# A change to a kernel

A Trainium2 kernel in raw Bass. Each change is traced through the code before it is run; then its result is given, and at the end why.

## The inputs

From the reference program:

~~~python
kernel_name = 'mk_decoder_preln_d1_seqx_r4_38d478'
~~~

The reference program's inputs, by name, type and shape:

~~~text
x: float32 [4, 512, 512]
ctx_1024: float32 [4, 512, 256]
L0_attn_W_DKV_w: float32 [128, 512]
L0_attn_W_DKV_b: float32 [128]
L0_attn_W_UK_w: float32 [2048, 128]
L0_attn_W_UK_b: float32 [2048]
L0_attn_W_UV_w: float32 [2048, 128]
L0_attn_W_UV_b: float32 [2048]
L0_attn_W_KR_w: float32 [64, 128]
L0_attn_W_KR_b: float32 [64]
L0_attn_W_DQ_w: float32 [384, 512]
L0_attn_W_DQ_b: float32 [384]
L0_attn_W_UQ_w: float32 [2048, 384]
L0_attn_W_UQ_b: float32 [2048]
L0_attn_W_QR_w: float32 [64, 128]
L0_attn_W_QR_b: float32 [64]
L0_attn_W_O_w: float32 [512, 2048]
L0_attn_W_O_b: float32 [512]
L0_xattn_Wq: float32 [128, 256]
L0_xattn_bq: float32 [128]
L0_xattn_Wk: float32 [128, 256]
L0_xattn_bk: float32 [128]
L0_ffn_router_w: float32 [8, 512]
L0_ffn_wg: float32 [8, 512, 352]
L0_ffn_wu: float32 [8, 512, 352]
L0_ffn_wd: float32 [8, 352, 512]
L0_ffn_sg: float32 [512, 704]
L0_ffn_su: float32 [512, 704]
L0_ffn_sd: float32 [704, 512]
~~~

## The kernel

This version passes the check below. Parts that the changes do not touch are left out, as marked.

~~~python
from contextlib import ExitStack
import concourse.bass as bass
from concourse import mybir
from concourse.alu_op_type import AluOpType as ALU
ACT = mybir.ActivationFunctionType
AX = mybir.AxisListType
F32 = mybir.dt.float32
F32R = mybir.dt.float32r
U32 = mybir.dt.uint32
I32 = mybir.dt.int32
P = 128
B, S, D = 4, 512, 512
QT = S // P
TT = B * QT
KD = D // P
# ... lines 16 to 20 left out
E, EH, NSH = 8, 352, 2
NE = E + NSH
KH = 3
HW = [128, 128, EH - 256]
EW = KD * 2 * EH + KH * D
LEAST = 2
SLOT_TILES = 2 * TT + E * LEAST
# ... lines 28 to 37 left out
def decoder_kernel(nc, x, proj_w, proj_b, heads_w, uq_b, uv_b, o_b, ctx_t, qk_w, qk_b,
                   router_w, gate_up_w, down_w, out):
    xv = x.rearrange("(t p) d -> p t d", p=P)
    ov = out.rearrange("(t p) d -> p t d", p=P)
    sorted_dram = nc.dram_tensor("sorted_rows", [(LAPS - 1) * FILL * P, D], F32, kind="Internal").ap()
    routed_dram = sorted_dram
    with ExitStack() as life:
        def sb(name, shape, dt=F32, stack=life):
            return stack.enter_context(nc.sbuf_tensor(name, shape, dt))
        def sem(name):
            return life.enter_context(nc.semaphore(name))
        resid = sb("resid", [P, TT, D])
        ident = sb("ident", [P, P])
        zero_rows = sb("zero_rows", [P, D])
        stats = sb("stats", [P, 2, QT, 6])
        moments = sb("moments", [P, 2, QT, 2])
# ... lines 54 to 61 stand in the diff
        latents = ExitStack()
        ckvT = sb("ckvT", [P, 2, B * S], F32R, latents)
        ckv = sb("ckv", [P, B, 2, QT, KVC], F32R, latents)
        n_sb = sb("n_sb", [P, 2, 2, 2, D], F32R, latents)
        cqT = sb("cqT", [P, 2, KQ, B * S], F32R, latents)
        pack = sb("pack", [P, PACK], F32, latents)
        m_sb = sb("m_sb", [P, 2, 2, QC], F32R, latents)
        qb_now = sb("qb_now", [P, 2], F32, latents)
        uqb = sb("uqb", [P, H], F32, latents)
        uvb = sb("uvb", [P, H], F32, latents)
        ob_cols = sb("ob_cols", [P, KD], F32, latents)
        ob_wide = pack[:, 0:KD * P]
        ob_row = pack[:, KD * P:KD * P + D]
        early = ExitStack()
        projw_raw = sb("projw_raw", [P, KD, D], F32, early)
        projw = sb("projw", [P, 2, KD, D], F32R, early)
        projb = sb("projb", [P, 1 + KQ], F32, early)
        xnT1 = sb("xnT1", [P, 2, 2, KD, S], F32R, early)
        xn1 = sb("xn1", [P, QT, D], F32, early)
        early.close()
        mid = ExitStack()
        qT = sb("qT", [P, 2, 2, S], F32R, mid)
        probs = sb("probs", [P, QT, S], F32, mid)
        pT = sb("pT", [P, 2, 2, QT, S], F32R, mid)
        mixT = sb("mixT", [P, 2, 2, 2, S], F32R, mid)
        mid.close()
# ... lines 88 to 94 stand in the diff
        qkw_raw = sb("qkw_raw", [P, KC, 2 * P], F32, late)
        qkw = sb("qkw", [P, 2, KC, 2 * P], F32R, late)
        qkb = sb("qkb", [P, 2], F32, late)
        qk3 = sb("qk3", [P, 2, 2, S], F32R, late)
        probs3 = sb("probs3", [P, QT, S], F32, late)
        pT3 = sb("pT3", [P, 2, 2, QT, S], F32R, late)
        xnT3 = sb("xnT3", [P, 2, 2, KD, S], F32R, late)
# ... lines 102 to 115 stand in the diff
        picked = sb("picked", [P, 2, 2, D], F32, last)
        grid_i = sb("grid_i", [P, 2, TT, E], I32, last)
        (logit, gate, pick, pick0, pick1, expert_no, tile_floor, rank, sum_a,
         sum_b) = (sb(f"grid{i}", [P, TT, E], F32, last) for i in range(10))
        top = sb("top", [P, TT, 8], F32, last)
        topi = sb("topi", [P, TT, 8], U32, last)
        topf = sb("topf", [P, TT, 8], F32, last)
        col16 = sb("col16", [P, TT], F32, last)
        col16b = sb("col16b", [P, TT], F32, last)
        tiles_of = sb("tiles_of", [P, E], F32, last)
        ends_a = sb("ends_a", [P, E], F32, last)
        ends_b = sb("ends_b", [P, E], F32, last)
        first_f = sb("first_f", [P, E + 1], F32, last)
        first_i = sb("first_i", [P, E + 1], I32, last)
        base = sb("base", [P, E], F32, last)
        choice_gate = sb("choice_gate", [P, 2, TT], F32, last)
        choice_slot = sb("choice_slot", [P, 2, TT], F32, last)
        choice_row = sb("choice_row", [P, 2, TT], U32, last)
        last.close()
        bank = [life.enter_context(nc.psum_tensor(f"bank{i}", [P, D], F32)) for i in range(8)]
        def trio(stage):
            return sem(f"{stage}_product"), sem(f"{stage}_high"), sem(f"{stage}_split")
        projw_loaded = sem("projw_loaded")
        bias_loaded = sem("bias_loaded")
        x_loaded = [sem(f"x_loaded{b}") for b in range(B)]
        ident_zero = sem("ident_zero")
        ident_ready = sem("ident_ready")
        var_ready = sem("var_ready")
        rstd_ready = sem("rstd_ready")
        vec_step = sem("vec_step")
        pack_loaded = sem("pack_loaded")
        fold_product, fold_high, fold_split = trio("fold")
# ... lines 148 to 168 left out
        ctx_loaded = [sem("ctx_loaded0"), sem("ctx_loaded1")]
        mixw_high = sem("mixw_high")
        ctx_high = sem("ctx_high")
        ctx_split = sem("ctx_split")
        norm3_ready = sem("norm3_ready")
        mix_product, mix_high, mix_split = trio("mix")
        scores3_ready = sem("scores3_ready")
        negmax3_ready = sem("negmax3_ready")
        exp3_done = sem("exp3_done")
        rowinv3_ready = sem("rowinv3_ready")
        probs3_ready = sem("probs3_ready")
# ... lines 180 to 187 stand in the diff
        gate_exp = sem("gate_exp")
        grids_ready = sem("grids_ready")
        picks_ready = sem("picks_ready")
        ranks_ready = sem("ranks_ready")
        slots_ready = sem("slots_ready")
        zero_ready = sem("zero_ready")
        zeroed = sem("zeroed")
        scattered = sem("scattered")
        ew_loaded = sem("ew_loaded")
        ew_high = sem("ew_high")
        ew_split = sem("ew_split")
# ... lines 199 to 212 left out
        def mm3(pe, acc, lhs, rhs, first, final):
            pe.matmul(acc, lhs[1], rhs[0], start=first, stop=False)
            pe.matmul(acc, lhs[0], rhs[1], start=False, stop=False)
            return pe.matmul(acc, lhs[0], rhs[0], start=False, stop=final)
        def both(t, *index):
            return t[(slice(None), 0) + index], t[(slice(None), 1) + index]
        def f32(ap):
            return ap.bitcast(F32)
        ALL = slice(None)
# ... lines 222 to 260 left out
        def mixing(context, project, score, invert, turn, stats3, var3, center3, rows3, mix, add, var4, center4, rows4):
# ... lines 262 to 264 left out
            for s in range(QT):
                score(0, s)
                stats3(0, s)
                invert(0, s)
            var3(0)
            turn(0, 0)
            turn(0, 1)
            for s in range(QT):
                center3(0, s)
                if s < 2:
                    turn(0, 2 + s)
            for s in range(QT):
                rows3(0, s)
            for b in range(B):
                ahead, behind = b + 1 < B, b > 0
                if ahead:
                    project(b + 1)
# ... lines 282 to 298 stand in the diff
                if behind:
# ... lines 300 to 340 stand in the diff
        mix_no = {}
# ... lines 342 to 350 stand in the diff
            with eng.Fori(0, UNITS // LAP - 2) as lap:
                for u in range(LAP, 2 * LAP):
                    iteration(u, lap)
            for u in range(UNITS - LAP, UNITS + 3):
                iteration(u, 0)
        def hold(eng, s, value):
            if not isinstance(value, int) or value > 0:
                eng.wait_ge(s, value)
        def first_unit(eng, e):
            least = LEAST * e if isinstance(e, int) else LEAST
            return TT + eng.value_load(first_i[0:1, bass.ds(e, 1)], min_val=least, max_val=SLOT_TILES)
        def units(eng, begin, unit, end):
# ... lines 363 to 372 left out
            with eng.Fori(1, E) as e:
                expert(e, "routed")
            start = first_unit(eng, E)
# ... lines 376 to 380 left out
        block = life.enter_context(nc.Block())
        @block.sync
        def _(sp):
            def load_x(b):
                sp.dma_start(resid[:, QT * b:QT * (b + 1), :], xv[:, QT * b:QT * (b + 1), :]).then_inc(x_loaded[b], 16)
            def load_head(h):
                sp.dma_start(pack[:], heads_w[h]).then_inc(pack_loaded, 16)
            load_x(0)
            for dst, src in ((projb, proj_b), (uqb, uq_b), (uvb, uv_b), (ob_cols, o_b)):
                sp.dma_start(dst[:], src).then_inc(bias_loaded, 16)
# ... lines 391 to 393 left out
            sp.wait_ge(fold_product, 2)
            load_head(1)
            sp.wait_ge(fold_product, 4)
            load_head(2)
            sp.wait_ge(zero_ready, 1)
            def lap(pair, another=True):
                sp.wait_ge(att_product, splits["F", 4, 0] + PER_LAP * (pair - 1))
                load_head(2 * pair + 1)
                with sp.Fori((pair - 1) * FILL, (pair - 1) * FILL + FILL) as i:
                    sp.dma_start(sorted_dram[bass.ds(i * P, P), :], zero_rows[:]).then_inc(zeroed, 16)
                if another:
                    sp.wait_ge(att_product, splits["F", 6, 0] + PER_LAP * (pair - 1))
                    load_head(2 * pair + 2)
            with sp.Fori(1, LAPS - 1) as pair:
                lap(pair)
            lap(LAPS - 1, another=False)
# ... lines 410 to 416 stand in the diff
                sp.dma_start(ctx_raw[:, b % 2, :, :], ctx_t[:, :, b * S:(b + 1) * S]).then_inc(ctx_loaded[b % 2], 16)
            def load_rows(n, src):
                hold(sp, x_product, n)
                sp.dma_start(rows[:], src).then_inc(rows_loaded, 16)
            def sorted_rows(n):
                return sorted_dram[bass.ds((n - TT) * P, P), :]
            sp.wait_ge(norm4_ready, TT)
            load_rows(0, xn4[:, 0, :])
            with sp.Fori(1, TT) as n:
                load_rows(n, xn4[:, bass.ds(n, 1), :].rearrange("p o d -> p (o d)"))
            sp.wait_ge(slots_ready, 1)
            sp.wait_ge(scattered, 16 * 2 * TT)
            stop = first_unit(sp, E)
            load_rows(TT, sorted_dram[0:P, :])
            with sp.Fori(TT + 1, stop) as n:
                load_rows(n, sorted_rows(n))
            load_rows(stop, xn4[:, 0, :])
            with sp.Fori(1, TT) as t:
                load_rows(stop + t, xn4[:, bass.ds(t, 1), :].rearrange("p o d -> p (o d)"))
            sp.wait_ge(stored, 16 * TT)
        @block.gpsimd
        def _(pool):
# ... lines 439 to 445 left out
            pool.memset(ident[:], 0.0).then_inc(ident_zero, 1)
            pool.wait_ge(ident_zero, 1)
            pool.affine_select(out=ident[:], in_=ident[:], compare_op=ALU.not_equal, fill=1.0, base=0,
# ... lines 449 to 451 left out
            def iteration(u, lap):
                for s in range(QT):
# ... lines 454 to 459 left out
                    if outs_of(u, s) and outs_of(u, s)[0] >= (LAPS - 1) * B and u >= UNITS - LAP:
# ... lines 461 to 464 left out
                        pool.tensor_tensor(resid[:, t, :], resid[:, t, :], ob_row, ALU.add).then_inc(obias_added, 1)
# ... lines 466 to 480 left out
            def load_expert(pos):
                hold(pool, ew_split, pos)
                pool.dma_start(ew_raw[:, 0:KD * 2 * EH], gate_up_w[pos]).then_inc(ew_loaded, 16)
                for k in range(KH):
                    o = KD * 2 * EH + k * D
# ... lines 486 to 492 left out
            mixing(ctx_low, none, none, probs_tile, none, none, lambda b: inverse_std(0), none, none, none, none, var4_pool,
                   none, none)
            pool.wait_ge(mixed_added, TT)
            pool.iota(grid_i[:, 0], pattern=[[0, TT], [1, E]], base=0, channel_multiplier=0)
            pool.iota(grid_i[:, 1], pattern=[[P, TT], [0, E]], base=0, channel_multiplier=0)
            pool.memset(ones4[:], 1.0).then_inc(grids_ready, 1)
            pool.wait_ge(grids_ready, 1)
            pool.affine_select(out=tri[:], in_=ones4[:], compare_op=ALU.is_gt, fill=0.0, base=0,
# ... lines 501 to 506 left out
            for t in range(TT):
                for c in range(2):
                    pool.indirect_dma_start(sorted_dram, bass.IndirectOffsetOnAxis(ap=choice_row[:, c, t:t + 1], axis=0),
                                            xn4[:, t, :], None).then_inc(scattered, 16)
# ... lines 511 to 514 left out
            stop = first_unit(pool, E)
# ... lines 516 to 530 left out
        def _(act):
            def copy(dst, src, scale=1.0):
                return act.activation(dst, src, ACT.Copy, scale=scale)
            def fold_high_part(kind, j, slot, src):
                if kind == "M":
                    return copy(m_sb[:, 0, j, :], src[:, 0:QC], SCALE)
                return copy(n_sb[:, slot, 0, j, :], src[:])
            act.dma_start(projw_raw[:], proj_w).then_inc(projw_loaded, 16)
            act.wait_ge(projw_loaded, 16)
            copy(projw[:, 0, :, :], projw_raw[:]).then_inc(projw_high, 1)
            def rows_high(b, t):
                act.wait_ge(proj_product, proj_no["rows", b, t])
                copy(xnT1[:, b % 2, 0, :, t * P:(t + 1) * P],
                     bank[t % 2][:].rearrange("p (k c) -> p k c", k=KD)).then_inc(proj_high, 1)
# ... lines 545 to 549 left out
            def turned_part(b):
                act.wait_ge(turned, 2 * b + 1)
                copy(ckv[:, b, 0, :, :], bank[6][:].rearrange("p (k c) -> p k c", k=QT)).then_inc(turned_high, 1)
# ... lines 553 to 558 left out
            def iteration(u, lap):
                tiles = lap * (QT * LAP)
                for s in range(QT):
                    if has(u):
                        act.wait_ge(att_product, split_no("T", u, s, lap))
                        copy(pT[:, u % 2, 0, :, s * P:(s + 1) * P],
# ... lines 565 to 576 left out
                        kind, j = fold_of(u)
                        act.wait_ge(att_product, split_no("F", u, 0, lap))
                        fold_high_part(kind, j, (u // LAP + lap + 1) % 2, bank[4]).then_inc(att_high, 1)
                    if s == 3 and has(u - 1):
                        v = u - 1
                        act.wait_ge(att_product, split_no("V", v, 0, lap))
                        copy(mixT[:, v // 2 % 2, v % 2, 0, :], bank[5][:]).then_inc(att_high, 1)
            act.wait_ge(proj_split, B * (QT + 1 + KQ))
            laps(act, iteration)
            def expert_high(pos):
                act.wait_ge(ew_loaded, 64 * pos + 64)
                for rws, c0, c1 in ((P, 0, EW - D), (HW[2], EW - D, EW)):
# ... lines 589 to 596 stand in the diff
                if bias is None:
                    copy(dst, src.rearrange("p (k c) -> p k c", k=k)).then_inc(mix_high, 1)
                else:
                    act.activation(dst, src, ACT.Identity, bias=bias).then_inc(mix_high, 1)
            def ctx_part(b):
                act.wait_ge(ctx_loaded[b % 2], 16 * (b // 2 + 1))
                if b:
                    act.wait_ge(mix_product, mix_no["project", b - 1, 1])
                copy(ctxT[:, 0, :, :], ctx_raw[:, b % 2, :, :]).then_inc(ctx_high, 1)
            def project_part(b):
                for i in range(2):
                    high(qk3[:, i, 0, :], mix_no["project", b, i], qkb[:, i:i + 1])
            def exp_tile(b, s):
                n = QT * b + s
                act.wait_ge(negmax3_ready, n + 1)
                act.activation(probs3[:, s, :], bank[s % 2][:], ACT.Exp, bias=negmax[:, n % 8:n % 8 + 1],
                               accum_out=rowsum[:, n % 8:n % 8 + 1]).then_inc(exp3_done, 1)
            def turn_part(b, s):
                high(pT3[:, b % 2, 0, :, s * P:(s + 1) * P], mix_no["turn", b, s], k=QT)
# ... lines 616 to 622 stand in the diff
            mixing(ctx_part, project_part, exp_tile, none, turn_part, none, none, none, rows3_part, mix_part, none, none,
                   none, rows4_part)
            act.wait_ge(gate_shift, 1)
            act.activation(gate[:], gate[:], ACT.Exp).then_inc(gate_exp, 1)
            def x_part(n):
                act.wait_ge(x_product, n + 1)
                copy(xT[:, 0], bank[4][:].rearrange("p (k c) -> p k c", k=KD)).then_inc(x_high, 1)
            def silu(n):
                act.wait_ge(gu_ready, n + 1)
                act.activation(silu_g[:], bank[0][:, 0:EH], ACT.Silu).then_inc(silu_done, 1)
            def hid_part(n):
                act.wait_ge(hidT_product, n + 1)
                for k, rws in ((slice(0, 2), P), (slice(2, 3), HW[2])):
                    copy(hidT[0:rws, 0, k, :],
                         bank[2][0:rws, k.start * P:k.stop * P].rearrange("p (k c) -> p k c", c=P)).then_inc(hidT_high, 1)
            def take_routed(n):
                act.wait_ge(y_ready, n + 1)
                act.wait_ge(routed_stored, (n - TT + 1) * 16)
                copy(y_out[:], bank[3][:]).then_inc(y_taken, 1)
# ... lines 642 to 664 left out
        def _(dve):
# ... lines 666 to 672 left out
            def variance(which=0):
# ... lines 674 to 676 left out
                dve.tensor_scalar(vareps[:, which], moments[:, which, :, 1], LN_EPS, None, ALU.add).then_inc(var_ready, 1)
# ... lines 678 to 683 left out
            def normalize(xn, b, ready, tiles_free, tiles_free_value):
# ... lines 685 to 688 left out
                hold(dve, tiles_free, tiles_free_value)
                for s in range(QT):
                    center(xn[:, s, :], b, s, norm).then_inc(ready, 1)
            def low(dst, src, hi, scale=1.0):
                return dve.scalar_tensor_tensor(dst, src, scale, f32(hi), ALU.mult, ALU.subtract)
            def low_bias(dst, src, bias, hi):
                return dve.scalar_tensor_tensor(dst, src, bias, f32(hi), ALU.add, ALU.subtract)
            def fold_low_part(kind, h, j, slot, src):
                if kind == "M":
                    dve.tensor_scalar(qb_now[:, j:j + 1], src[:, QC:QC + 1], SCALE, None, ALU.mult)
                    dve.tensor_tensor(ob_cols[:], ob_cols[:], src[:, QC + 1:QC + 1 + KD], ALU.add)
                    return low(m_sb[:, 1, j, :], src[:, 0:QC], m_sb[:, 0, j, :], SCALE)
                return low(n_sb[:, slot, 1, j, :], src[:], n_sb[:, slot, 0, j, :])
            def rows_low(b, t):
                dve.wait_ge(proj_high, proj_no["rows", b, t])
                low(xnT1[:, b % 2, 1, :, t * P:(t + 1) * P], bank[t % 2][:].rearrange("p (k c) -> p k c", k=KD),
# ... lines 705 to 724 left out
            low(projw[:, 1, :, :], projw_raw[:], projw[:, 0, :, :]).then_inc(projw_split, 1)
            projections(rows_low, latent_low, turned_part, fold_first)
            def invert(n, lap):
                dve.wait_ge(exp_done, n + 1 + lap * (QT * LAP))
                dve.reciprocal(rowinv[:, n % 8:n % 8 + 1], rowsum[:, n % 8:n % 8 + 1]).then_inc(rowinv_ready, 1)
            def iteration(u, lap):
                tiles = lap * (QT * LAP)
                q, v = u + 2, u - 1
                for s in range(QT):
                    n = QT * (u + 1) + s
                    if has((n - 1) // QT):
                        invert(n - 1, lap)
# ... lines 737 to 740 left out
                    if has(u):
                        dve.wait_ge(att_high, split_no("T", u, s, lap))
                        low(pT[:, u % 2, 1, :, s * P:(s + 1) * P], bank[2 + s % 2][:].rearrange("p (k c) -> p k c", k=QT),
# ... lines 744 to 751 left out
                    if s == 1 and u == UNITS - LAP:
                        dve.wait_ge(att_split, split_no("F", u - 2, 0, 0))
                        for k in range(KD):
# ... lines 755 to 757 left out
                        dve.wait_ge(ob_product, 1)
                        dve.tensor_copy(ob_row, bank[4][:]).then_inc(ob_ready, 1)
                    if outs_of(u, s):
                        bb, i = outs_of(u, s)
                        m = QT * bb + i
                        t = QT * (bb % B) + i
                        dve.wait_ge(out_ready, m + 1 + lap * (QT * LAP // 2))
                        dve.tensor_tensor(resid[:, t, :], resid[:, t, :], bank[6 + m % 2][:], ALU.add).then_inc(out_added, 1)
                    if s == 3 and has(v):
                        dve.wait_ge(att_high, split_no("V", v, 0, lap))
                        low(mixT[:, v // 2 % 2, v % 2, 1, :], bank[5][:], mixT[:, v // 2 % 2, v % 2, 0, :]).then_inc(att_split, 1)
# ... lines 769 to 776 stand in the diff
                src = split_bank(n)[:]
                if bias is None:
                    low(dst, src.rearrange("p (k c) -> p k c", k=k), hi).then_inc(mix_split, 1)
                else:
                    low_bias(dst, src, bias, hi).then_inc(mix_split, 1)
            def project_low(b):
                for i in range(2):
                    split(qk3[:, i, 1, :], qk3[:, i, 0, :], mix_no["project", b, i], qkb[:, i:i + 1])
            def score_max(b, s):
                n = QT * b + s
                dve.wait_ge(scores3_ready, n + 1)
# ... lines 788 to 793 left out
            def part_low(t, b, s, n, k=KD):
                part = (slice(None), slice(s * P, (s + 1) * P))
                split(t[(ALL, b % 2, 1) + part], t[(ALL, b % 2, 0) + part], n, k=k)
            def turn_low(b, s):
                part_low(pT3, b, s, mix_no["turn", b, s], QT)
            def rows3_low(b, s):
                part_low(xnT3, b, s, mix_no["rows3", b, s])
            def stats3(b, s):
                dve.wait_ge(obias_added, QT * b + s + 1)
                stats_step["3", b] = own(row_stats(b, s))
# ... lines 804 to 806 left out
            def center3(b, s):
                if b:
                    dve.wait_ge(mix_product, mix_no["rows3", b - 1, s])
                center(xn3[:, s, :], b, s, norm_of["3", b]).then_inc(norm3_ready, 1)
            def add(b, s):
                t = QT * b + s
                dve.wait_ge(mixed_ready, t + 1)
                dve.tensor_tensor(resid[:, t, :], resid[:, t, :], bank[6 + t % 2][:], ALU.add).then_inc(mixed_added, 1)
                dve.wait_ge(mixed_added, t + 1)
                stats_step["4", b] = own(row_stats(b, s, 1))
            def var4(b):
                dve.wait_ge(vec_step, stats_step["4", b])
# ... lines 819 to 828 stand in the diff
                return row.unsqueeze(1).to_broadcast([P, TT, E])
            def then(op):
                dve.wait_ge(vec_step, own(op))
            dve.wait_ge(grids_ready, 2)
            then(dve.tensor_copy(expert_no[:], grid_i[:, 0]))
            then(dve.tensor_copy(tile_floor[:], grid_i[:, 1]))
            dve.wait_ge(logits_ready, TT)
            then(dve.tensor_copy(logit[:], bank[5][:, 0:TT * E].rearrange("p (t e) -> p t e", e=E)))
            then(dve.tensor_reduce(col16[:], logit[:], AX.X, ALU.max))
            dve.tensor_tensor(gate[:], logit[:], wide(col16[:]), ALU.subtract).then_inc(gate_shift, 1)
            dve.wait_ge(gate_exp, 1)
            then(dve.tensor_reduce(col16[:], gate[:], AX.X, ALU.add))
            then(dve.reciprocal(col16b[:], col16[:]))
            then(dve.tensor_tensor(gate[:], gate[:], wide(col16b[:]), ALU.mult))
            for t in range(TT):
                n = own(dve.max(top[:, t, :], gate[:, t, :]))
            dve.wait_ge(vec_step, n)
            for t in range(TT):
                n = own(dve.max_index(topi[:, t, :], top[:, t, :], gate[:, t, :]))
            dve.wait_ge(vec_step, n)
            then(dve.tensor_copy(topf[:], topi[:]))
            dve.tensor_tensor(pick0[:], expert_no[:], wide(topf[:, :, 0]), ALU.is_equal)
            then(dve.tensor_tensor(pick1[:], expert_no[:], wide(topf[:, :, 1]), ALU.is_equal))
            dve.tensor_tensor(pick[:], pick0[:], pick1[:], ALU.add).then_inc(picks_ready, 1)
            dve.wait_ge(picks_ready, 1)
            then(dve.tensor_tensor(gate[:], gate[:], pick[:], ALU.mult))
            then(dve.tensor_reduce(col16[:], gate[:], AX.X, ALU.add))
            then(dve.tensor_scalar(col16[:], col16[:], GATE_EPS, None, ALU.add))
            then(dve.reciprocal(col16b[:], col16[:]))
            then(dve.tensor_tensor(gate[:], gate[:], wide(col16b[:]), ALU.mult))
            dve.wait_ge(ranks_ready, 1)
            counts = bank[5][:, TT * E:2 * TT * E].rearrange("p (t e) -> p t e", e=E)
            dve.tensor_copy(rank[:], bank[5][:, 0:TT * E].rearrange("p (t e) -> p t e", e=E))
            then(dve.tensor_copy(sum_a[:], counts))
            def running(a, b, shape, size):
                d = 1
                while d < size:
                    dve.tensor_tensor(b[:, d:size], a[:, d:size], a[:, 0:size - d], ALU.add)
# ... lines 867 to 870 left out
            total, spare = running(sum_a, sum_b, None, TT)
            tokens_of = total[:, TT - 1, :]
            then(dve.tensor_tensor(spare[:], across(tokens_of), tile_floor[:], ALU.is_gt))
            then(dve.tensor_reduce(tiles_of[:], spare[:].rearrange("p t e -> p e t"), AX.X, ALU.add))
            then(dve.tensor_scalar(ends_a[:], tiles_of[:], float(LEAST), None, ALU.max))
            then(dve.tensor_copy(tiles_of[:], ends_a[:]))
            ends, _ = running(ends_a, ends_b, None, E)
            dve.memset(first_f[:, 0:1], 0.0)
            then(dve.tensor_copy(first_f[:, 1:E + 1], ends[:]))
# ... lines 880 to 882 left out
            then(dve.tensor_tensor(rank[:], rank[:], total[:], ALU.add))
            then(dve.tensor_tensor(rank[:], rank[:], counts, ALU.subtract))
            then(dve.tensor_tensor(rank[:], rank[:], across(base[:]), ALU.add))
            for c, chosen in enumerate((pick0, pick1)):
                then(dve.tensor_tensor(spare[:], chosen[:], gate[:], ALU.mult))
                then(dve.tensor_reduce(choice_gate[:, c, :], spare[:], AX.X, ALU.add))
                then(dve.tensor_tensor(spare[:], chosen[:], rank[:], ALU.mult))
                then(dve.tensor_reduce(choice_slot[:, c, :], spare[:], AX.X, ALU.add))
            dve.tensor_copy(choice_row[:], choice_slot[:]).then_inc(slots_ready, 1)
            def x_low(n):
                dve.wait_ge(x_high, n + 1)
                low(xT[:, 1], bank[4][:].rearrange("p (k c) -> p k c", k=KD), xT[:, 0]).then_inc(x_split, 1)
# ... lines 895 to 897 left out
            def hid_low(n):
                dve.wait_ge(hidT_high, 2 * n + 2)
                for k, rws in ((slice(0, 2), P), (slice(2, 3), HW[2])):
                    low(hidT[0:rws, 1, k, :], bank[2][0:rws, k.start * P:k.stop * P].rearrange("p (k c) -> p k c", c=P),
                        hidT[0:rws, 0, k, :]).then_inc(hidT_split, 1)
            def take(n, tile, stage):
                row = resid[:, bass.ds(tile, 1), :].rearrange("p o d -> p (o d)")
                dve.wait_ge(y_ready, n + 1)
                dve.tensor_tensor(row, row, bank[3][:], ALU.add).then_inc(y_taken, 1)
                if stage == "combined":
                    dve.wait_ge(gathered, 32 * (tile + 1))
                    dve.wait_ge(y_taken, n + 1)
                    for c in range(2):
                        if c:
                            dve.wait_ge(combining, tile + 1)
                        dve.scalar_tensor_tensor(row, picked[:, bass.ds(tile % 2, 1), c, :].rearrange("p o d -> p (o d)"),
                                                 choice_gate[:, c, bass.ds(tile, 1)], row,
                                                 ALU.mult, ALU.add).then_inc(combined if c else combining, 1)
# ... lines 916 to 931 left out
        def _(pe):
            def fold(kind, h, acc):
                if kind == "M":
                    for r in range(KQ):
                        pe.matmul(acc[:, r * P:(r + 1) * P], pack[:, O_UQ + r * P:O_UQ + (r + 1) * P],
                                  pack[:, O_UK:O_UK + KVC], start=True, stop=True)
                    pe.matmul(acc[:, QC:QC + 1], pack[:, O_UK:O_UK + KVC], uqb[:, bass.ds(h, 1)], start=True, stop=True)
                    for k in range(KD):
                        op = pe.matmul(acc[:, QC + 1 + k:QC + 2 + k], pack[:, O_WO + k * P:O_WO + (k + 1) * P],
                                       uvb[:, bass.ds(h, 1)], start=True, stop=True)
                    return op
                return pe.matmul(acc[:], pack[:, O_UV:O_UV + KVC], pack[:, O_WO:O_WO + D], start=True, stop=True)
            def rows_turn(b, t):
# ... lines 945 to 947 left out
                for k in range(KD):
                    op = pe.transpose(bank[t % 2][:, k * P:(k + 1) * P], xn1[:, t, k * P:(k + 1) * P], ident[:])
                op.then_inc(proj_product, 1)
            def latent(b, m):
# ... lines 952 to 957 left out
                for k in range(KD):
                    op = mm3(pe, bank[2 + m][:], both(projw, k, slice(m * P, (m + 1) * P)), both(xnT1[:, b % 2], k, ALL),
                             k == 0, k == KD - 1)
                op.then_inc(proj_product, 1)
            def turn(b):
                pe.wait_ge(proj_split, proj_no["latent", b, 0])
                if b < 2:
                    pe.wait_ge(fold_split, 2 * b + 2)
                if b:
                    pe.wait_ge(turned_high, b)
                    pe.wait_ge(turned_low, b)
                for part in range(2):
                    for t in range(QT):
                        c = b * S + t * P
                        op = pe.transpose(bank[6 + part][:, t * P:(t + 1) * P], f32(ckvT[:, part, c:c + P]), ident[:])
                    op.then_inc(turned, 1)
# ... lines 974 to 983 left out
            projections(rows_turn, latent, turn, fold_first)
# ... lines 985 to 987 left out
            def iteration(u, lap):
# ... lines 989 to 993 left out
                for s in range(QT):
                    if has(u + 1):
                        n = QT * (u + 1) + s
                        hold(pe, exp_done, n - 1 + tiles)
                        mm3(pe, bank[s % 2][:], both(qT[:, (u + 1) % 2], slice(s * P, (s + 1) * P)),
                            both(ckvT, slice(b_s * S, (b_s + 1) * S)), True, True).then_inc(scores_ready, 1)
                    if has(u):
# ... lines 1001 to 1004 left out
                        for k in range(QT):
                            op = pe.transpose(bank[2 + s % 2][:, k * P:(k + 1) * P], probs[:, s, k * P:(k + 1) * P], ident[:])
                        op.then_inc(att_product, 1)
                    if has(q) and s in (0, 2):
# ... lines 1009 to 1015 left out
                        for k in ((0, 1) if s == 0 else (2,)):
                            op = mm3(pe, bank[4][:], both(m_sb, q % 2, slice(k * P, (k + 1) * P)),
                                     both(cqT, k, slice(b_q * S, (b_q + 1) * S)), k == 0, k == KQ - 1)
# ... lines 1019 to 1026 left out
                    if s == 3 and u == UNITS - LAP:
                        pe.wait_ge(att_split, split_no("Q", q, 0, lap))
                        pe.wait_ge(ob_spread, 1)
                        for k in range(KD):
                            op = pe.matmul(bank[4][:, k * P:(k + 1) * P], ob_wide[:, k * P:(k + 1) * P], ident[:],
                                           start=True, stop=True)
                        op.then_inc(ob_product, 1)
                    if has(v):
# ... lines 1035 to 1038 left out
                        op = mm3(pe, bank[5][:], both(ckv[:, b_v], s, ALL), both(pT[:, v % 2], s, ALL), s == 0, s == QT - 1)
                        if s == QT - 1:
                            op.then_inc(att_product, 1)
                    if outs_of(u, s):
                        bb, i = outs_of(u, s)
                        m = QT * bb + i
                        pe.wait_ge(att_split, split_no("V", 2 * bb + 1, 0, lap))
                        hold(pe, out_added, m - 1 + lap * (QT * LAP // 2))
                        slot = (bb // B + lap) % 2
                        for j in range(2):
                            op = mm3(pe, bank[6 + m % 2][:], both(mixT[:, bb % 2, j], slice(i * P, (i + 1) * P)),
                                     (n_sb[:, slot, 0, j, :], n_sb[:, slot, 1, j, :]), j == 0, j == 1)
# ... lines 1051 to 1058 stand in the diff
                for i in range(2):
                    acc = begin_split(mix_no["project", b, i])
                    for k in range(KC):
                        op = mm3(pe, acc[:], both(qkw, k, slice(i * P, (i + 1) * P)), both(ctxT, k, ALL),
                                 k == 0, k == KC - 1)
                    op.then_inc(mix_product, 1)
            def scores3(b, s):
                n = QT * b + s
                if s == 0:
                    pe.wait_ge(mix_split, mix_no["project", b, 1])
                hold(pe, exp3_done, n - 1)
                mm3(pe, bank[s % 2][:], both(qk3[:, 0], slice(s * P, (s + 1) * P)), both(qk3[:, 1], ALL), True, True).then_inc(scores3_ready, 1)
            def rows3(b, s):
                pe.wait_ge(norm3_ready, QT * b + s + 1)
                acc = begin_split(mix_no["rows3", b, s])
                for k in range(KD):
                    op = pe.transpose(acc[:, k * P:(k + 1) * P], xn3[:, s, k * P:(k + 1) * P], ident[:])
                op.then_inc(mix_product, 1)
            def turn3(b, s):
                pe.wait_ge(probs3_ready, QT * b + s + 1)
                acc = begin_split(mix_no["turn", b, s])
                for k in range(QT):
                    op = pe.transpose(acc[:, k * P:(k + 1) * P], probs3[:, s, k * P:(k + 1) * P], ident[:])
                op.then_inc(mix_product, 1)
            def mix3(b, s):
                t = QT * b + s
                if s == 0:
                    pe.wait_ge(mix_split, max(mix_no["turn", b, QT - 1], mix_no["rows3", b, QT - 1]))
                hold(pe, mixed_added, t - 1)
                for k in range(QT):
                    op = mm3(pe, bank[6 + t % 2][:], both(xnT3[:, b % 2], k, slice(s * P, (s + 1) * P)),
                             both(pT3[:, b % 2], k, ALL), k == 0, k == QT - 1)
# ... lines 1091 to 1108 stand in the diff
            logits(B - 1, QT - 1)
            pe.wait_ge(gate_shift, 1)
            def turn_rows(n):
                pe.wait_ge(rows_loaded, 16 * n + 16)
                hold(pe, x_split, n)
                for k in range(KD):
                    op = pe.transpose(bank[4][:, k * P:(k + 1) * P], rows[:, k * P:(k + 1) * P], ident[:])
                op.then_inc(x_product, 1)
            def gate_up(n, slot):
                pe.wait_ge(x_split, n + 1)
                for half in range(2):
                    for k in range(KD):
                        o = k * 2 * EH + half * EH
                        op = mm3(pe, bank[half][:, 0:EH], both(xT, k, ALL), (ew[:, slot, 0, o:o + EH], ew[:, slot, 1, o:o + EH]),
                                 k == 0, k == KD - 1)
                op.then_inc(gu_ready, 1)
            def turn_hid(n):
                pe.wait_ge(hid_ready, n + 1)
                hold(pe, hidT_split, 2 * n)
                for k in range(KH):
                    op = pe.transpose(bank[2][0:HW[k], k * P:(k + 1) * P], hid[:, k * P:k * P + HW[k]], ident[:])
                op.then_inc(hidT_product, 1)
            def down(n, slot):
                pe.wait_ge(hidT_split, 2 * n + 2)
                hold(pe, y_taken, n)
                for k in range(KH):
                    o = KD * 2 * EH + k * D
                    rws = HW[k]
                    op = mm3(pe, bank[3][:], (hidT[0:rws, 0, k, :], hidT[0:rws, 1, k, :]),
# ... lines 1138 to 1157 left out
            pe.matmul(bank[5][:, 0:TT * E], tri[:], pick[:].rearrange("p t e -> p (t e)"), start=True, stop=True)
            pe.matmul(bank[5][:, TT * E:2 * TT * E], ones4[:], pick[:].rearrange("p t e -> p (t e)"), start=True,
                      stop=True).then_inc(ranks_ready, 1)
            units(pe, begin, unit, end)
def kernel(**inputs):
# ... lines 1163 to 1176 left out
    data = {
# ... lines 1178 to 1187 left out
        "router_w": tiles(f["router_w"].T),
        "gate_up_w": gu.reshape(NE, KD, P, 2 * EH).transpose(0, 2, 1, 3).reshape(NE, P, KD * 2 * EH),
# ... lines 1190 to 1198 left out
~~~

## The check

Each version is built for the chip and then run in the instruction-level simulator with its race detector on. The run must end, and the outputs must be finite and agree with the reference within bounds. A version can fail by a data race, a semaphore race, a deadlock, NaN or inf, wrong values, a read of memory that it has not written, or a refusal by the build. The simulator fills memory that was never written with NaN and refuses most reads of bytes that still belong to an earlier tile.

## Change 1, to the kernel above

~~~diff
--- before.py
+++ after.py
@@ -54,8 +54,7 @@
         rstd = sb("rstd", [P, 2, QT])
         vareps = sb("vareps", [P, 2, QT])
         neg_half = sb("neg_half", [P, QT])
-        routw_raw = sb("routw_raw", [P, KD, E])
-        routw = sb("routw", [P, 2, KD, E], F32R)
+        routw = sb("routw", [P, KD, E])
         negmax = sb("negmax", [P, 8])
         rowsum = sb("rowsum", [P, 8])
         rowinv = sb("rowinv", [P, 8])
@@ -88,7 +87,7 @@
         latents.close()
         late = ExitStack()
         xn4 = sb("xn4", [P, TT, D], F32, late)
-        xT4 = sb("xT4", [P, 2, 2, KD, P], F32R, late)
+        xT4 = sb("xT4", [P, 2, KD, P], F32, late)
         xn3 = sb("xn3", [P, QT, D], F32, late)
         ctx_raw = sb("ctx_raw", [P, 2, KC, S], F32, late)
         ctxT = sb("ctxT", [P, 2, KC, S], F32R, late)
@@ -102,14 +101,13 @@
         late.close()
         last = ExitStack()
         last.enter_context(nc.sbuf_tensor("xn4_kept", [P, TT, D], F32))
-        last.enter_context(nc.sbuf_tensor("xT4_kept", [P, 2, 2, KD, P], F32R))
-        xT = xT4[:, 0]
         rows = sb("rows", [P, D], F32, last)
         silu_g = sb("silu_g", [P, EH], F32, last)
         hid = sb("hid", [P, EH], F32, last)
         y_out = sb("y_out", [P, D], F32, last)
         tri = sb("tri", [P, P], F32, last)
         ones4 = sb("ones4", [P, P], F32, last)
+        xT = sb("xT", [P, 2, KD, P], F32R, last)
         ew_raw = sb("ew_raw", [P, EW], F32, last)
         ew = sb("ew", [P, 2, 2, EW], F32R, last)
         hidT = sb("hidT", [P, 2, KH, P], F32R, last)
@@ -180,8 +178,8 @@
         mixed_ready = sem("mixed_ready")
         mixed_added = sem("mixed_added")
         rout_loaded = sem("rout_loaded")
-        rout_high = sem("rout_high")
-        rout_split = sem("rout_split")
+        rows4_turned = sem("rows4_turned")
+        rows4_taken = sem("rows4_taken")
         norm4_ready = sem("norm4_ready")
         logits_ready = sem("logits_ready")
         gate_shift = sem("gate_shift")
@@ -282,17 +280,16 @@
                     if b + 2 < B:
                         context(b + 2)
                 mix(b, 0)
-                if ahead:
-                    score(b + 1, 0)
-                    stats3(b + 1, 0)
-                    stats3(b + 1, 1)
-                    invert(b + 1, 0)
-                    score(b + 1, 1)
                 if behind:
                     center4(b - 1, 0)
                     center4(b - 1, 1)
                     rows4(b - 1, 0)
                 if ahead:
+                    score(b + 1, 0)
+                    score(b + 1, 1)
+                    stats3(b + 1, 0)
+                    invert(b + 1, 0)
+                    stats3(b + 1, 1)
                     invert(b + 1, 1)
                 add(b, 0)
                 mix(b, 1)
@@ -300,41 +297,40 @@
                     rows4(b - 1, 1)
                 if ahead:
                     score(b + 1, 2)
+                    score(b + 1, 3)
                     stats3(b + 1, 2)
+                    invert(b + 1, 2)
                     stats3(b + 1, 3)
+                    invert(b + 1, 3)
                     var3(b + 1)
-                    invert(b + 1, 2)
-                    score(b + 1, 3)
                 if behind:
                     center4(b - 1, 2)
                     center4(b - 1, 3)
-                    rows4(b - 1, 2)
-                if ahead:
-                    invert(b + 1, 3)
                 add(b, 1)
                 mix(b, 2)
                 if behind:
+                    rows4(b - 1, 2)
+                if ahead:
+                    for s in range(QT):
+                        center3(b + 1, s)
+                    rows3(b + 1, 0)
+                    rows3(b + 1, 1)
+                    turn(b + 1, 0)
+                add(b, 2)
+                mix(b, 3)
+                if behind:
                     rows4(b - 1, 3)
                 if ahead:
-                    turn(b + 1, 0)
-                    center3(b + 1, 0)
-                    center3(b + 1, 1)
                     turn(b + 1, 1)
-                    rows3(b + 1, 0)
-                    rows3(b + 1, 1)
-                add(b, 2)
-                mix(b, 3)
-                if ahead:
+                    rows3(b + 1, 2)
                     turn(b + 1, 2)
-                    center3(b + 1, 2)
-                    center3(b + 1, 3)
+                    rows3(b + 1, 3)
                     turn(b + 1, 3)
-                    rows3(b + 1, 2)
-                    rows3(b + 1, 3)
                 add(b, 3)
                 var4(b)
             for s in range(QT):
                 center4(B - 1, s)
+            for s in range(QT):
                 rows4(B - 1, s)
         def none(*_):
             pass
@@ -342,9 +338,9 @@
         def count_mix(kind):
             return lambda *step: mix_no.update({(kind,) + step: len(mix_no) + 1})
         mixing(none, lambda b: [count_mix("project")(b, i) for i in range(2)], none, none, count_mix("turn"), none, none,
-               none, count_mix("rows3"), none, none, none, none, count_mix("rows4"))
+               none, count_mix("rows3"), none, none, none, none, none)
         def split_bank(n):
-            return bank[2 + n % 3]
+            return bank[2 + n % 2]
         def laps(eng, iteration):
             for u in range(-2, LAP):
                 iteration(u, 0)
@@ -410,7 +406,7 @@
             sp.wait_ge(att_product, splits["Q", UNITS - 1, 0])
             sp.dma_start(qkw_raw[:], qk_w).then_inc(mixw_loaded, 16)
             sp.dma_start(qkb[:], qk_b).then_inc(mixw_loaded, 16)
-            sp.dma_start(routw_raw[:], router_w).then_inc(rout_loaded, 16)
+            sp.dma_start(routw[:], router_w).then_inc(rout_loaded, 16)
             for b in range(B):
                 if b >= 2:
                     sp.wait_ge(ctx_split, b - 1)
@@ -589,8 +585,6 @@
                     copy(ew[0:rws, pos % 2, 0, c0:c1], ew_raw[0:rws, c0:c1]).then_inc(ew_high, 1)
             act.wait_ge(mixw_loaded, 32)
             copy(qkw[:, 0, :, :], qkw_raw[:]).then_inc(mixw_high, 1)
-            act.wait_ge(rout_loaded, 16)
-            copy(routw[:, 0, :, :], routw_raw[:]).then_inc(rout_high, 1)
             def high(dst, n, bias=None, k=KD):
                 act.wait_ge(mix_product, n)
                 src = split_bank(n)[:]
@@ -616,7 +610,8 @@
             def rows3_part(b, s):
                 high(xnT3[:, b % 2, 0, :, s * P:(s + 1) * P], mix_no["rows3", b, s])
             def rows4_part(b, s):
-                high(xT4[:, s % 2, 0], mix_no["rows4", b, s])
+                act.wait_ge(rows4_turned, QT * b + s + 1)
+                copy(xT4[:, s % 2], bank[4][:].rearrange("p (k c) -> p k c", k=KD)).then_inc(rows4_taken, 1)
             def mix_part(b, s):
                 if (b, s) == (B - 1, 2):
                     expert_high(0)
@@ -769,8 +764,6 @@
             laps(dve, iteration)
             dve.wait_ge(mixw_high, 1)
             low(qkw[:, 1, :, :], qkw_raw[:], qkw[:, 0, :, :]).then_inc(mixw_high, 1)
-            dve.wait_ge(rout_high, 1)
-            low(routw[:, 1, :, :], routw_raw[:], routw[:, 0, :, :]).then_inc(rout_split, 1)
             stats_step, norm_of = {}, {}
             def split(dst, hi, n, bias=None, k=KD):
                 dve.wait_ge(mix_high, n)
@@ -819,10 +812,8 @@
                 norm_of["4", b] = variance(1)
             def center4(b, s):
                 center(xn4[:, QT * b + s, :], b, s, norm_of["4", b], 1).then_inc(norm4_ready, 1)
-            def rows4_low(b, s):
-                split(xT4[:, s % 2, 1], xT4[:, s % 2, 0], mix_no["rows4", b, s])
             mixing(none, project_low, score_max, invert3, turn_low, stats3, var3, center3, rows3_low, none, add, var4,
-                   center4, rows4_low)
+                   center4, none)
             def wide(col):
                 return col.unsqueeze(2).to_broadcast([P, TT, E])
             def across(row):
@@ -1051,8 +1042,9 @@
                         op.then_inc(out_ready, 1)
             laps(pe, iteration)
             pe.wait_ge(mixw_high, 2)
+            pe.wait_ge(rout_loaded, 16)
             def begin_split(n):
-                hold(pe, mix_split, n - 3)
+                hold(pe, mix_split, n - 2)
                 return split_bank(n)
             def project3(b):
                 pe.wait_ge(ctx_split, b + 1)
@@ -1091,18 +1083,18 @@
                 op.then_inc(mixed_ready, 1)
             def logits(b, s):
                 t = QT * b + s
-                pe.wait_ge(mix_split, mix_no["rows4", b, s])
+                pe.wait_ge(rows4_taken, t + 1)
                 for k in range(KD):
-                    op = mm3(pe, bank[5][:, t * E:(t + 1) * E], both(xT4[:, t % 2], k, ALL), both(routw, k, ALL),
-                             k == 0, k == KD - 1)
+                    op = pe.matmul(bank[5][:, t * E:(t + 1) * E], xT4[:, t % 2, k], routw[:, k],
+                                   start=k == 0, stop=k == KD - 1)
                 op.then_inc(logits_ready, 1)
             def rows4(b, s):
                 t = QT * b + s
                 pe.wait_ge(norm4_ready, t + 1)
-                acc = begin_split(mix_no["rows4", b, s])
+                hold(pe, rows4_taken, t)
                 for k in range(KD):
-                    op = pe.transpose(acc[:, k * P:(k + 1) * P], xn4[:, t, k * P:(k + 1) * P], ident[:])
-                op.then_inc(mix_product, 1)
+                    op = pe.transpose(bank[4][:, k * P:(k + 1) * P], xn4[:, t, k * P:(k + 1) * P], ident[:])
+                op.then_inc(rows4_turned, 1)
                 if t:
                     logits((t - 1) // QT, (t - 1) % QT)
             mixing(none, project3, scores3, none, turn3, none, none, none, rows3, mix3, none, none, none, rows4)
~~~

### Trace

1. The diff, in order.
- `routw_raw` goes. `routw` becomes plain F32 `[P, KD, E]`, 128 B, in `life`.
- `xT4` shrinks from `[P, 2, 2, KD, P]` F32R (8192 B) to `[P, 2, KD, P]` F32 (4096 B).
- `xT4_kept` and the alias `xT = xT4[:, 0]` go. `xT` becomes its own 4096 B tensor after `ones4`.
- Semaphores `rout_high` and `rout_split` go; `rows4_turned` and `rows4_taken` come.
- `mixing` is reordered.
- `rows4` leaves `mix_no`, and `split_bank` uses banks 2 and 3.
- SP loads `routw` directly.
- ACT drops the router split; `rows4_part` copies bank 4 into `xT4`.
- DVE drops the router low part and `rows4_low`.
- PE waits `rout_loaded`, `begin_split` holds `n - 2`, and logits become single fp32 matmuls.

2. The split banks. Split n uses bank `2 + n % 2`, and its predecessor in that bank is n-2. `hold(pe, mix_split, n - 2)` gives 1 at n=3, the value reached when DVE finished split 1. DVE's wait on `mix_high` puts ACT's read before its own. The first trips n=1, 2 need no hold: PE has waited `mixw_high` 2, and DVE raises the second of those after `laps(dve, iteration)`. Every kind that uses `begin_split` (project, turn, rows3) is counted in `mix_no` by the same `mixing` function. The numbering therefore matches on PE, ACT and DVE.

3. Bank 4. Tile t=0: PE waits `norm4_ready` 1, transposes, and raises `rows4_turned` to 1. ACT waits 1, copies to `xT4[:, 0]`, and raises `rows4_taken` to 1. Tile 1: `hold(pe, rows4_taken, 1)` orders the overwrite of bank 4. Tile 15 holds 15. Then `turn_rows(0)` writes bank 4 only after `logits(B - 1, QT - 1)`, which waits `rows4_taken` 16. Bank 4 is ordered.

4. `xT4` slots inside the mixing phase. ACT writes slot t%2 after `rows4_turned` t+1. Tile 2 overwrites slot 0, last read by logits 0. PE issues logits 0 at the end of `rows4` for tile 1, ahead of tile 2's transposes, and matmuls complete in program order. The increment of `rows4_turned` to 3 therefore follows logits 0. The same holds for tile 15 against logits 13.

5. The operands of logits. `xT4[:, t % 2, k]` is `[128, 128]` fp32 and `routw[:, k]` is `[128, 8]` fp32, so both sides are F32 in SBUF and the output is 8 columns of bank 5. `routw` is written by SP's DMA, and PE waits `rout_loaded` 16 before the phase. The operands are legal and written.

6. The reordered `mixing`: can it close a cycle? For b=1, PE runs mix(1,0), rows4(0,0), scores3(2,0), scores3(2,1). DVE runs center4(0,0), center4(0,1), then the two score maxima. rows4(0,0) waits `norm4_ready` 1, which center4 raises earlier in DVE's list. scores3 at n=8 holds `exp3_done` 7, and at n=11 holds 10, meaning exp for s=0 and 1, whose maxima stand earlier on DVE. `stats3` waits only `obias_added`. `center3(b+1, s)` waits `rows3` of batch b, which PE issued in the previous trip. Then rows3(2,0) waits `norm3_ready` 9, and its split follows in DVE's list. No cycle shows. `probs3` for b+1 is written after `scores3_ready`, and PE issued turn(b, ...) earlier.

7. Layout of `late` against `last`. Both stacks start at the same base, since `latents.close()` and `late.close()` free everything above it. Offsets per partition in `late`:
- `xn4`: 16*512*4 = 32768 B, 0 to 32768.
- `xT4`: slot 0 at 32768 to 34816, slot 1 at 34816 to 36864.
- `xn3`: 36864 to 45056.

In `last`, `xn4_kept` covers 0 to 32768, and next comes `rows`, 2048 B at 32768 to 34816. `silu_g` is at 34816 to 36224, and `hid` follows to 37632. `y_out` ends at 39680, `tri` at 40192, `ones4` at 40704, and `xT` at 44800. `ew_raw` starts at 44800, the same distance into `xn3` as before (48896 against an `xn3` at 40960).

So `rows` now lies exactly on `xT4` slot 0. Before the change `xT4_kept` held those 8192 B, and `rows` lay on `xn3`.

8. Is the first write of `rows` ordered after the last use of slot 0? SP runs `sp.wait_ge(norm4_ready, TT)`, then `load_rows(0, xn4[:, 0, :])`. Inside it, `hold(sp, x_product, n)` with n=0 is an int not above 0, so there is no wait. The DMA into `rows[:]` goes once `norm4_ready` is 16.

The tail of `mixing` is now `for s in range(QT): center4(B - 1, s)` followed by `for s in range(QT): rows4(B - 1, s)`. DVE's four `center4` calls raise `norm4_ready` to 16 without waiting on any of tiles 12 to 15. Tile 14 on PE waits `norm4_ready` 15, then ACT runs `copy(xT4[:, s % 2], ...)` into slot 0, and PE's logits 14 reads slot 0 after `rows4_taken` 15. No wait on SP names `rows4_turned`, `rows4_taken` or `logits_ready` before the DMA. The lines from the context loads to this DMA are all printed.

9. Could another chain supply the order? `norm4_ready` 16 implies DVE passed add(3,3), hence mix3(3,3) on PE. In PE's list rows4(2,3) follows mix3(3,3), and tiles 12 to 15 come after that. Nothing implies they are done. The ACT write of slot 0 for tiles 12 and 14, and the PE reads by logits 12 and 14, stand unordered against the DMA write of the same 2048 bytes. If the DMA lands between tile 14's copy and its logits, logits take token rows for transposed rows; if a copy lands after the DMA, the first rows are spoiled. The pair is unordered on every schedule.

10. The other new overlaps. `silu_g` on slot 1 is written after `gu_ready`, which PE raises after logits 15. `hid` needs the silu result; its writer is left out, but it serves the same unit. `tri` and `ones4` on `xn3` are written after `mixed_added` TT, which follows rows3 of batch 3 through mix3. `xT` on `xn3` is written by ACT after `x_product`. None of these is open.

11. Weighing. Banks, semaphore counts and the reordered schedule hold up. Removing the reservation over `xT4` puts `rows` on slot 0, and the SP load is gated only on `norm4_ready`, which comes before the last tiles use that slot. The forecast is that the race detector reports SP's write of `rows` against ACT's write or PE's read of `xT4`. Wrong values could follow from it, but the race is met first.

Verdict before the run: it fails with a data race (chance of passing: 5 in 100).

### Result

The version failed with a data race.

~~~text
RaceCondition: Single-core race (core 0)
WRITE(ctx_raw) without proper synchronization with prior op READ(n_sb) which is PE instruction #4196, but this WRITE is only synchronized with PE instructions through #4181. The current op is SDMA packets on HWDGE queue of SP (qSPDynamicHW) engines 0,1,2,3,4,5,6,7,8,9,10,11,12,13,14,15 (#76 on engine 0).
Prior Instruction I-6782 :  PE Matmult out=[dt.float32@bank7_set:[[512, 128], [1, 512]]] in=[dt.float32r@n_sb_set+3072:[[4096, 128], [1, 512]], dt.float32r@mixT_set+2176:[[4096, 128], [1, 128]]] start_tensor_calc=False stop_tensor_calc=False tile_size=(128, 128) tile_position=(0, 0) 
Current Instruction I-137 :  SP DMACopy out=[dt.float32@ctx_raw_set:[[2048, 128], [512, 2], [1, 512]]] in=[dt.float32@ctx_t_set:[[2048, 256], [1, 1], [1, 512]]] queue=qSPDynamicHW mode=Copy oob_is_err=True cce_op=AluOpType.bypass single_packet=False ant_dge_precooked=False  update:S[ctx_loaded0]+=16
~~~

## Trying a fix

SP's DMA into `ctx_raw` is unordered after PE #4196, an output matmul reading `n_sb_set+3072`; PE is known only through #4181. Relative to the common base, `n_sb` spans bytes 32768 to 49152. The halved `xT4` line moves `ctx_raw` from 49152 to 45056, so its slot 0 covers `n_sb` elements 3072 to 4095. SP waits for `splits["Q", UNITS - 1, 0]`, which covers the old neighbour `cqT`, not the later output matmuls. The 4096 lost bytes must return: allocating `xT` there keeps it separate and restores the offsets without delaying the load. The same lost reservation causes step 8's hazard: `rows` lies on `xT4` slot 0. Reserving both tensors in `last` returns `rows` to 40960.

~~~diff
--- before.py
+++ after.py
@@ -89,4 +89,5 @@
         xn4 = sb("xn4", [P, TT, D], F32, late)
         xT4 = sb("xT4", [P, 2, KD, P], F32, late)
+        xT = sb("xT", [P, 2, KD, P], F32R, late)
         xn3 = sb("xn3", [P, QT, D], F32, late)
         ctx_raw = sb("ctx_raw", [P, 2, KC, S], F32, late)
@@ -102,4 +103,6 @@
         last = ExitStack()
         last.enter_context(nc.sbuf_tensor("xn4_kept", [P, TT, D], F32))
+        last.enter_context(nc.sbuf_tensor("xT4_kept", [P, 2, KD, P], F32))
+        last.enter_context(nc.sbuf_tensor("xT_kept", [P, 2, KD, P], F32R))
         rows = sb("rows", [P, D], F32, last)
         silu_g = sb("silu_g", [P, EH], F32, last)
@@ -108,5 +111,4 @@
         tri = sb("tri", [P, P], F32, last)
         ones4 = sb("ones4", [P, P], F32, last)
-        xT = sb("xT", [P, 2, KD, P], F32R, last)
         ew_raw = sb("ew_raw", [P, EW], F32, last)
         ew = sb("ew", [P, 2, 2, EW], F32R, last)
~~~

`ctx_raw` starts at 49152 again, beyond `n_sb`, and `rows` at 40960, beyond both `xT4` slots. `ew_raw` begins at 48896 as in the passing kernel, so no space is added over that version. `xT` stays private until ACT fills it. The remaining risk is the reordered `mixing`: left-out waits on Pool and DVE could hide an expert load that now meets a late reader. The printed counts show no such case, so a pass is likely. Chance of passing: 85 in 100.

The patched version passed the check.

The pass confirms that the restored layout cures the reported race, without a new wait; the patched version was not run on a chip. "The 4096 lost bytes must return" is too strong: an SP wait on `out_ready` for the last output matmul would also order the load. "The same lost reservation" is wrong: step 8's hazard comes from the dropped `xT4_kept`. No run tested that hunk alone. The 4096 bytes per partition saved in `late`, and as many in `last`, are given up.

## Why change 1 failed

By the code and the Trainium skill ("Trainium Architecture — The Big Picture"), engines are ordered only by semaphores, so a byte that one engine has used and that another engine, or a DMA that another engine issues, reuses needs waits that cover those last uses. Before the change the layout met this: the context load fell on a tensor whose readers SP's wait on the last Q product already covered. A chip's DMA could replace output weights before PE reads them; this is not run.

The trace in hindsight. The outcome was reached by a wrong cause.

Step 11 is false: "the race detector reports SP's write of `rows`". The report names `ctx_raw` and `n_sb`.

Step 7 stopped its `late` offsets at the end of `xn3`, exactly where `ctx_raw` begins, and compared only with `last`, never with `latents`. Step 10's "The other new overlaps" therefore lacks this one.

The race of `rows` against `xT4` slot 0 in steps 7 to 9 follows from the printed waits, but no run shows it: the failing run stopped earlier, and the patched version keeps the two apart. Step 10 rested on a left-out writer for `hid`.

To carry over. When a tensor in a reused stack changes size or is dropped, recompute the start of every later tensor against the stack that held those bytes before. Check that its first write is ordered after the last reads and writes of the newly overlapped bytes.
